# A change to a kernel

A Trainium2 kernel in Tile for eight cores. Each change is traced through the code before it is run; then its result is given, and at the end why.

## The inputs

From the reference program:

~~~python
kernel_name = 'mk_adaln_ffn_d1_seqx_r2_ff45a4'
~~~

The reference program's inputs, by name, type and shape, before any split over the cores:

~~~text
x: bfloat16 [32, 128, 2048]
cond_128: bfloat16 [32, 128]
fside_S_0: bfloat16 [128]
L0_cond_weight: bfloat16 [128, 32, 9]
L0_cond_c_weight: bfloat16 [128, 128]
L0_ffn_gate: bfloat16 [8, 16]
L0_ffn_kernel: bfloat16 [2048, 2048]
L0_ffn_bias: bfloat16 [2048]
L0_ffn_lora_A: bfloat16 [16, 32, 2048]
L0_ffn_lora_B: bfloat16 [16, 2048, 32]
L0_ffn_lora_A_shared: bfloat16 [32, 2048]
L0_ffn_lora_B_shared: bfloat16 [2048, 32]
~~~

## The kernel

This version passes the check below.

~~~python
from contextlib import ExitStack
from itertools import zip_longest
import ml_dtypes
import numpy as np
import concourse.bass as bass
import concourse.tile as tile
from concourse import mybir
from concourse.libnrt import PhysicalAddress, logical_to_physical_core_id
from concourse.masks import make_identity
from concourse.replica_groups import get_dma_mask_from_physical
BF16 = mybir.dt.bfloat16
F32 = mybir.dt.float32
ADD = mybir.AluOpType.add
MULT = mybir.AluOpType.mult
ENG = mybir.EngineType
GROUPS = [list(range(8))]
def input_shard_spec():
    every = ("core_a", "core_b", "hbm")
    return {
        "x": (every, None, None),
        "cond_128": (every, None),
        "L0_ffn_lora_A": (None, every, None),
        "L0_ffn_lora_B": (None, every, None),
    }
def _route(arm):
    rank = arm.logical % 8
    first = arm.logical - rank
    phys = [logical_to_physical_core_id(first + r, arm.node_id_4) for r in range(8)]
    pa = PhysicalAddress.from_phys(phys[0], node_id=arm.node_id_4)
    return rank, pa, [get_dma_mask_from_physical(p, phys[0]) for p in phys]
def kernel(tc, ins, outs):
    nc = tc.nc
    x = ins["x"]
    out = outs[0]
    NB, L, CB = 4, 2048, 4
    diag = np.zeros((128, 16), np.float32)
    for p in range(128):
        diag[p, p % 8] = 1.0
        diag[p, 8 + p // 64 * 4 + p % 4] = 1.0
    diag_d = nc.inline_tensor(diag, name="lora_diag")
    spread = np.zeros((16, 256), np.float32)
    for a in range(16):
        spread[a, 8 * a : 8 * a + 8] = 1.0
        for h in range(2):
            spread[a, 128 + 64 * h + 4 * a : 132 + 64 * h + 4 * a] = 1.0
    spread_d = nc.inline_tensor(spread.astype(ml_dtypes.bfloat16), name="lora_spread")
    with (
        ExitStack() as stack,
        tc.sbuf_pool(name="keep", bufs=1) as keep,
        tc.sbuf_pool(name="wpool", bufs=CB) as wpool,
        tc.tile_pool(name="dramp", bufs=1, space=bass.MemoryType.DRAM) as dramp,
    ):
        x_nat = keep.tile([128, NB, L], BF16, name="x_nat")
        hT = keep.tile([128, 16, NB * 128], BF16, name="hT")
        AT = keep.tile([128, 16, 2, 32], BF16, name="AT")
        BT = keep.tile([128, L], BF16, name="BT")
        AxT = keep.tile([128, 2, 128], BF16, name="AxT")
        biasB = keep.tile([128, L], BF16, name="biasB")
        kern = ins["L0_ffn_kernel"][:, :].rearrange("(B b i) m -> b B i m", B=4, b=128)
        wt = [None] * CB
        def load_w(cb, eng, dst):
            loads = [
                eng.dma_start(out=dst[:, B], in_=kern[:, B, :, cb * 512 : (cb + 1) * 512]) for B in range(4)
            ]
            return loads[0]
        def prefetch_w(cb, after):
            wt[cb] = wpool.tile([128, 4, 4, 512], BF16, name="wt")
            first = load_w(cb, nc.sync, wt[cb])
            tc.add_manual_dep(
                first.ins, after.ins.name,
                mybir.DependencyInfo(mybir.DependencyClass.Sync, mybir.DependencyReason.DATA),
                reason="other transfers go first",
            )
        pmain = stack.enter_context(tc.psum_pool(name="pmain", bufs=4))
        ps1 = stack.enter_context(tc.psum_pool(name="ps1", bufs=4))
        def new_acc():
            return pmain.tile([128, 512], F32, name="pm")
        def main_mm(ps, cb, n, k0, k1, lo=0, hi=512, start=False, stop=False):
            mms = [
                nc.tensor.matmul(
                    ps[:, lo:hi],
                    lhsT=hT[:, kt, n * 128 : (n + 1) * 128],
                    rhs=wt[cb][:, kt // 4, 3 - kt % 4, lo:hi],
                    start=start and kt == k0,
                    stop=stop and kt == k1 - 1,
                )
                for kt in range(k0, k1)
            ]
            return mms[0]
        def low_rank(cb, accs, start, stop):
            for ps, n, lo, hi in accs:
                rows = slice(64 * (n % 2), 64 * (n % 2) + 64)
                nc.tensor.matmul(
                    ps[:, lo:hi],
                    lhsT=AxT[rows, n // 2, :],
                    rhs=BT[rows, cb * 512 + lo : cb * 512 + hi],
                    start=start,
                    stop=stop,
                )
        def add_bias(cb, n):
            cols = slice(cb * 512, (cb + 1) * 512)
            nc.vector.tensor_tensor(out=x_nat[:, n, cols], in0=x_nat[:, n, cols], in1=biasB[:, cols], op=ADD)
        def add_x(ps, cb, n, lo=0, hi=512):
            xs = x_nat[:, n, cb * 512 + lo : cb * 512 + hi]
            nc.vector.tensor_tensor(out=xs, in0=ps[:, lo:hi], in1=xs, op=ADD)
        ready = [None] * (CB + 1)
        def prepare(cb):
            if cb == CB:
                return
            accs = []
            for i, (_, n, lo, hi) in enumerate([p for p in pieces if p[0] == cb]):
                ps = (
                    ps1.tile([128, 512], F32, name="ps") if i % 2 else pmain.tile([128, 512], F32, name="pm")
                )
                accs.append((ps, n, lo, hi))
            even = [a for a in accs if a[1] % 2 == 0]
            odd = [a for a in accs if a[1] % 2 == 1]
            order = [a for pair in zip_longest(odd, even) for a in pair if a is not None]
            low_rank(cb, order, True, False)
            ready[cb] = accs
        split = {(CB - 1, n): [0, 256, 512] for n in range(1, NB)}
        pieces = []
        for cb in range(CB):
            for n in range(NB):
                at = split.get((cb, n), [0, 512])
                pieces += [(cb, n, lo, hi) for lo, hi in zip(at, at[1:])]
        units = [(*p, 0, 128) for p in pieces[:-1]] + [(*pieces[-1], r, r + 32) for r in range(0, 128, 32)]
        ov = out[:, :, :].rearrange("(r n) o m -> n o r m", n=NB)
        def deliver(cc, sems, land0, land1, part, late):
            for arm in tc.SwitchCoreId([ENG.Pool, ENG.SP, ENG.Activation], n=256):
                rank, pa, masks = _route(arm)
                if rank == 0:
                    cc.wait_entry_barrier(synchronizes=[land0[:], land1[:]])
                    each = sum(m.bit_count() for m in masks[1:])
                for u, (cb, n, lo, hi, p0, p1) in enumerate(part):
                    land, t = (land0, n) if cb == 0 else (land1, (cb - 1) * NB + n)
                    sem = sems[u]
                    cols = slice(cb * 512 + lo, cb * 512 + hi)
                    if rank != 0:
                        cc.remote_dma(
                            land[p0:p1, t, rank - 1, lo:hi],
                            x_nat[p0:p1, n, cols],
                            remote_sem=sem,
                            pid=pa.pnc,
                            routing_id=pa.rid,
                            dma_engine_mask=masks[rank],
                        )
                        continue
                    left = len(part) - u
                    store = nc.gpsimd if left > late else (nc.scalar if left % 2 else nc.sync)
                    if p0 == 0:
                        nc.gpsimd.dma_start(out=ov[n][:, 0, cols], in_=x_nat[:, n, cols])
                    cc.wait_inc(sem, each, acquire=[land[p0:p1, t, :, lo:hi]])
                    store.dma_start(out=ov[n][p0:p1, 1:8, cols], in_=land[p0:p1, t, :, lo:hi])
        def compute(cb):
            for i, (ps, n, lo, hi) in enumerate(ready[cb]):
                if lo == 0:
                    add_bias(cb, n)
                half = 8 if i == len(ready[cb]) - 1 else 16
                main_mm(ps, cb, n, 0, half, lo, hi, stop=half == 16)
                if half < 16:
                    prepare(cb + 1)
                    main_mm(ps, cb, n, half, 16, lo, hi, stop=True)
                add_x(ps, cb, n, lo, hi)
        with (
            tc.sbuf_pool(name="p1", bufs=1) as p1,
            ExitStack() as open_here,
        ):
            open_here.enter_context(
                tc.manual_schedule(engines={ENG.PE, ENG.Activation, ENG.DVE, ENG.SP, ENG.Pool})
            )
            XS = 1056
            w_sb = p1.tile([128, 32, 9], BF16, name="w_sb")
            nc.sync.dma_start(out=w_sb[:], in_=ins["L0_cond_weight"][:, :, :])
            nc.scalar.dma_start(out=x_nat[:, 0, 0:XS], in_=x[0, :, 0:XS])
            nc.sync.dma_start(out=x_nat[:, 0, XS:], in_=x[0, :, XS:])
            cw_sb = p1.tile([128, 128], BF16, name="cw_sb")
            nc.sync.dma_start(out=cw_sb[:], in_=ins["L0_cond_c_weight"][:, :])
            cond = p1.tile([NB, 128], BF16, name="cond")
            nc.sync.dma_start(out=cond[:], in_=ins["cond_128"][:, :])
            biasr = p1.tile([128, 128], BF16, name="biasr")
            nc.vector.memset(biasr[:], 0.0)
            nc.sync.dma_start(out=biasr[0:1, :], in_=ins["fside_S_0"][:].rearrange("(u o) -> u o", u=1))
            dummy = p1.tile([128, 512], BF16, name="dummy")
            nc.vector.memset(dummy[:], 0.0)
            warm = p1.tile([1, 8], F32, name="warm")
            nc.vector.memset(warm[:], 0.0)
            nc.scalar.copy(out=warm[:], in_=warm[:])
            ident = keep.tile([128, 128], BF16, name="ident")
            make_identity(nc, ident[:])
            w4 = p1.tile([128, 12, 4, 32], BF16, name="w4")
            nc.vector.memset(w4[:], 0.0)
            ones = p1.tile([128, 128], BF16, name="ones")
            nc.vector.memset(ones[:], 1.0)
            X4 = p1.tile([128, NB, 4, 514], BF16, name="X4")
            nc.vector.memset(X4[:, :, :, 0:1], 0.0)
            nc.vector.memset(X4[:, :, :, 513:514], 0.0)
            nc.sync.dma_start(out=x_nat[:, 1, :], in_=x[1, :, :])
            wt[0] = wpool.tile([128, 4, 4, 512], BF16, name="wt")
            load_w(0, nc.sync, wt[0])
            rb = p1.tile([128, 1024], BF16, name="rb")
            nc.sync.dma_start(
                out=rb[:], in_=ins["L0_ffn_lora_B"][:, :, :].rearrange("a (v w) r -> (a v) (w r)", v=8)
            )
            ra = p1.tile([128, 1024], BF16, name="ra")
            la = ins["L0_ffn_lora_A"][:, :, :].rearrange("a r l -> (a r) l")
            for h in range(2):
                nc.sync.dma_start(out=ra[64 * h : 64 * h + 64, :], in_=la[:, 1024 * h : 1024 * h + 1024])
            nc.sync.dma_start(out=x_nat[:, 2, :], in_=x[2, :, :])
            sa = p1.tile([128, 512], BF16, name="sa")
            for B in range(4):
                nc.sync.dma_start(
                    out=sa[32 * B : 32 * B + 32, :], in_=ins["L0_ffn_lora_A_shared"][:, 512 * B : 512 * B + 512]
                )
            sb = p1.tile([128, 16, 32], BF16, name="sb")
            nc.sync.dma_start(
                out=sb[:], in_=ins["L0_ffn_lora_B_shared"][:, :].rearrange("(p c) r -> p c r", c=16)
            )
            nc.sync.dma_start(out=x_nat[:, 3, :], in_=x[3, :, :])
            nc.sync.dma_start(
                out=biasB[:],
                in_=ins["L0_ffn_bias"][:].rearrange("(u o) -> u o", u=1).broadcast_to([128, L]),
            )
            g16 = p1.tile([16, 8], BF16, name="g16")
            nc.gpsimd.dma_start(out=g16[:], in_=ins["L0_ffn_gate"][:, :].rearrange("b a -> a b"))
            spr = p1.tile([16, 256], BF16, name="spr")
            nc.gpsimd.dma_start(out=spr[:], in_=spread_d[:, :])
            dg = p1.tile([128, 16], F32, name="dg")
            nc.gpsimd.dma_start(out=dg[:], in_=diag_d[:, :])
            pd = ps1.tile([128, 512], F32, name="ps")
            for _ in range(5):
                nc.tensor.matmul(pd[:], lhsT=dummy[:, 0:128], rhs=dummy[:], start=True, stop=True)
            for j, put in enumerate(
                [nc.vector.tensor_copy, nc.vector.tensor_copy, nc.scalar.copy, nc.gpsimd.tensor_copy]
            ):
                put(out=w4[:, 3 - j : 12 - j, j, :], in_=w_sb[:].rearrange("p c k -> p k c"))
            T = p1.tile([128, 12, 128], BF16, name="T")
            for q in range(3):
                pst = ps1.tile([128, 4, 128], F32, name="ps")
                for s in range(4):
                    nc.tensor.matmul(pst[:, s, :], lhsT=w4[:, 4 * q + s, :, :], rhs=ident[:], start=True, stop=True)
                nc.scalar.copy(out=T[:, 4 * q : 4 * q + 4, :], in_=pst[:])
            pcw = ps1.tile([128, 128], F32, name="ps")
            nc.tensor.matmul(pcw[:], lhsT=cw_sb[:], rhs=ident[:], start=True, stop=True)
            cwT = p1.tile([128, 128], BF16, name="cwT")
            nc.scalar.copy(out=cwT[:], in_=pcw[:])
            pcd = ps1.tile([128, NB], F32, name="ps")
            nc.tensor.matmul(pcd[:], lhsT=cond[:], rhs=ident[0:NB, 0:NB], start=True, stop=True)
            condB = p1.tile([128, NB, 128], BF16, name="condB")
            nc.scalar.copy(
                out=condB[:], in_=pcd[:].rearrange("p (n u) -> p n u", u=1).broadcast_to([128, NB, 128])
            )
            def spread_x(n, who, lo=0, hi=L):
                for g in range(4):
                    for j in range(4):
                        e = who[4 * g + j]
                        dst = X4[32 * j : 32 * j + 32, n, g, 1 + lo // 4 : 1 + hi // 4]
                        src = x_nat[32 * g : 32 * g + 32, n, lo:hi].rearrange("p (b j) -> p j b", j=4)[:, j, :]
                        if e == "v":
                            nc.vector.tensor_copy(out=dst, in_=src)
                        elif e == "p":
                            nc.gpsimd.tensor_copy(out=dst, in_=src)
                        else:
                            nc.scalar.copy(out=dst, in_=src)
            def conv_mm(n, B):
                ps = ps1.tile([128, 4, 128], F32, name="ps")
                for g in range(4):
                    for d in range(3):
                        lo = 128 * B + d
                        last = nc.tensor.matmul(
                            ps[:, :, 32 * g : 32 * g + 32],
                            lhsT=X4[:, n, g, lo : lo + 128],
                            rhs=T[:, 4 * d : 4 * d + 4, 32 * g : 32 * g + 32],
                            start=d == 0,
                            stop=d == 2,
                        )
                return ps, last
            def conv_out(n, B, ps):
                nc.vector.tensor_tensor(
                    out=hT[:, 4 * B : 4 * B + 4, n * 128 : (n + 1) * 128],
                    in0=ps[:],
                    in1=cb_sb[:, n : n + 1, :].broadcast_to([128, 4, 128]),
                    op=ADD,
                )
            def conv(n):
                for B in range(4):
                    ps, last = conv_mm(n, B)
                    conv_out(n, B, ps)
                return last
            spread_x(0, "vvpvvpvpvvpvpvvp", 0, XS)
            c0 = [conv_mm(0, 0)[0]]
            pcb = ps1.tile([128, NB, 128], F32, name="ps")
            nc.tensor.matmul(
                pcb[:], lhsT=ones[:],
                rhs=biasr[:].rearrange("p (u o) -> p u o", u=1).broadcast_to([128, NB, 128]),
                start=True, stop=False,
            )
            for n in range(NB):
                nc.tensor.matmul(pcb[:, n, :], lhsT=condB[:, n, :], rhs=cwT[:], start=False, stop=n == NB - 1)
            cb_sb = p1.tile([128, NB, 128], F32, name="cb_sb")
            spread_x(0, "vpvavpvavpvavpva", XS, L)
            nc.scalar.copy(out=cb_sb[:], in_=pcb[:])
            c0.append(conv_mm(0, 1)[0])
            for B in range(2):
                conv_out(0, B, c0[B])
            for B in range(2, 4):
                conv_out(0, B, conv_mm(0, B)[0])
            acc = [None] * NB
            acc[0] = new_acc()
            main_mm(acc[0], 0, 0, 0, 8, start=True)
            pg = ps1.tile([128, 2, 8], F32, name="ps")
            for h in range(2):
                nc.tensor.matmul(
                    pg[:, h], lhsT=spr[:, 128 * h : 128 * h + 128], rhs=g16[:], start=True, stop=True
                )
            GBA = p1.tile([128, 2, 8, 8], BF16, name="GBA")
            main_mm(acc[0], 0, 0, 8, 12)
            spread_x(1, "papvapavpapvpapv")
            for h in range(2):
                nc.vector.tensor_tensor(
                    out=GBA[:, h],
                    in0=pg[:, h].rearrange("p (b u) -> p b u", u=1).broadcast_to([128, 8, 8]),
                    in1=dg[:, 8 * h : 8 * h + 8].rearrange("p (u v) -> p u v", u=1).broadcast_to([128, 8, 8]),
                    op=MULT,
                )
            conv(1)
            a2a_in = p1.tile([128, 8, 128], BF16, name="a2a_in")
            a2a_out = p1.tile([128, 8, 128], BF16, name="a2a_out")
            plb = ps1.tile([128, 8, 8, 8], F32, name="ps")
            for k in range(8):
                nc.tensor.matmul(
                    plb[:, k], lhsT=rb[:, 128 * k : 128 * k + 128], rhs=GBA[:, 0], start=True, stop=True
                )
            nc.scalar.copy(
                out=a2a_in[:, :, 64:128].rearrange("p b (v k) -> p k b v", k=8), in_=plb[:]
            )
            pla = ps1.tile([128, 8, 8, 8], F32, name="ps")
            rav = ra[:].rearrange("p (B b i) -> p B i b", B=2, i=4)
            for m in range(8):
                nc.tensor.matmul(
                    pla[:, m], lhsT=rav[:, m // 4, 3 - m % 4, :], rhs=GBA[:, 1], start=True, stop=True
                )
            nc.scalar.copy(
                out=a2a_in[:, :, 0:64].rearrange("p b (m q) -> p m b q", q=8), in_=pla[:]
            )
            with tc.collective(replica_groups=GROUPS, shared_outs=[a2a_out[:]], sems=1) as cc:
                inc = cc.remote_dma_broadcast_einops(
                    a2a_out[:], a2a_in[:], remote_sem=cc.sems[0], rearrange="R P S F -> S P R F"
                )
                cc.wait_inc(cc.sems[0], inc, acquire=[a2a_out[:]])
            main_mm(acc[0], 0, 0, 12, 16)
            psa = ps1.tile([128, 4, 128], F32, name="ps")
            sav = sa[:].rearrange("p (b i) -> p i b", i=4)
            for i in range(4):
                nc.tensor.matmul(psa[:, i], lhsT=sav[:, 3 - i, :], rhs=ident[:], start=True, stop=True)
            nc.scalar.copy(
                out=AT[:, :, 1, :].rearrange("p (B i) r -> p i B r", i=4),
                in_=psa[:].rearrange("p i (B r) -> p i B r", B=4),
            )
            psB = ps1.tile([128, 4, 128], F32, name="ps")
            for q in range(4):
                nc.tensor.matmul(psB[:, q], lhsT=sb[:, 4 * q : 4 * q + 4, :], rhs=ident[:], start=True, stop=True)
            BTs = BT[32:64, :].rearrange("r (p q c) -> r c q p", q=4, c=4)
            for c in range(4):
                nc.scalar.copy(out=BTs[:, c], in_=psB[32 * c : 32 * c + 32])
            nc.sync.dma_start(out=BT[96:128, :], in_=BT[32:64, :])
            spread_x(2, "vvpavpvapvpavpva")
            acc[1] = new_acc()
            first_mm = main_mm(acc[1], 0, 1, 0, 16, start=True)
            for cb in (1, 2):
                prefetch_w(cb, first_mm)
            spread_x(3, "vpavpavpavpavpav")
            for h in range(2):
                nc.vector.tensor_copy(
                    out=AT[:, 8 * h : 8 * h + 8, 0, :].rearrange("p m (s r) -> p s m r", s=8),
                    in_=a2a_out[:, :, 0:64].rearrange("p s (m h r) -> p h s m r", h=2, r=4)[:, h],
                )
            for r0 in (0, 64):
                BTo = BT[r0 : r0 + 32, :].rearrange("r (s f w) -> r w s f", s=8, w=4)
                for w in range(4):
                    nc.vector.tensor_copy(out=BTo[:, w], in_=a2a_out[32 * w : 32 * w + 32, :, 64:128])
            Ax = keep.tile([128, NB, 64], BF16, name="Ax")
            def ax_mm(n0):
                pax = ps1.tile([128, 2, 64], F32, name="ps")
                for n in range(2):
                    for kt in range(16):
                        nc.tensor.matmul(
                            pax[:, n, :], lhsT=hT[:, kt, (n0 + n) * 128 : (n0 + n + 1) * 128], rhs=AT[:, kt],
                            start=kt == 0, stop=kt == 15,
                        )
                nc.vector.tensor_copy(out=Ax[:, n0 : n0 + 2], in_=pax[:])
            def ax_t(n0):
                paT = ps1.tile([128, 128], F32, name="ps")
                for n in range(2):
                    nc.tensor.matmul(
                        paT[64 * n : 64 * n + 64, :], lhsT=Ax[:, n0 + n, :], rhs=ident[:], start=True, stop=True
                    )
                nc.scalar.copy(out=AxT[:, n0 // 2, :], in_=paT[:])
            ax_mm(0)
            for n in range(2):
                add_bias(0, n)
            for B in range(4):
                ps, _ = conv_mm(2, B)
                conv_out(2, B, ps)
                if B == 1:
                    ax_t(0)
            for B in range(4):
                ps, _ = conv_mm(3, B)
                conv_out(3, B, ps)
                if B == 0:
                    low_rank(0, [(acc[n], n, 0, 512) for n in range(2)], False, True)
                    for n in range(2):
                        add_x(acc[n], 0, n)
        with tc.sbuf_pool(name="landp", bufs=1) as landp:
            land0 = dramp.tile([128, NB, 7, 512], BF16, name="land0")
            land1 = landp.tile([128, (CB - 1) * NB, 7, 512], BF16, name="land1")
            with tc.collective(replica_groups=GROUPS, shared_outs=[land0[:], land1[:]], sems=len(units)) as cc:
                with tc.manual_schedule(engines={ENG.PE, ENG.DVE, ENG.SP, ENG.Pool, ENG.Activation}):
                    ax_mm(2)
                    acc[2] = new_acc()
                    first_mm = main_mm(acc[2], 0, 2, 0, 4, start=True)
                    prefetch_w(3, first_mm)
                    ax_t(2)
                    for n in range(2, NB):
                        add_bias(0, n)
                    main_mm(acc[2], 0, 2, 4, 8)
                    acc[3] = new_acc()
                    low_rank(0, [(acc[3], 3, 0, 512)], True, False)
                    low_rank(0, [(acc[2], 2, 0, 512)], False, False)
                    prepare(1)
                    main_mm(acc[2], 0, 2, 8, 16, stop=True)
                    add_x(acc[2], 0, 2)
                    main_mm(acc[3], 0, 3, 0, 16, stop=True)
                    add_x(acc[3], 0, 3)
                    for cb in range(1, CB):
                        compute(cb)
                    deliver(cc, cc.sems, land0, land1, units, 7)
~~~

## The check

Each version is built for the chip and then run in the instruction-level simulator with its race detector on. The run must end, and the outputs must be finite and agree with the reference within bounds. A version can fail by a data race, a semaphore race, a deadlock, NaN or inf, wrong values, a read of memory that it has not written, or a refusal by the build. The simulator fills memory that was never written with NaN and refuses most reads of bytes that still belong to an earlier tile. Tile gives a tile its slot at its first write; tiles of one tag take their slots in the order in which the code first writes them, while other ready work may be reordered; a deadlock over slots is found when the kernel is built.

## Change 1, to the kernel above

~~~diff
--- before.py
+++ after.py
@@ -118,47 +118,66 @@
             order = [a for pair in zip_longest(odd, even) for a in pair if a is not None]
             low_rank(cb, order, True, False)
             ready[cb] = accs
-        split = {(CB - 1, n): [0, 256, 512] for n in range(1, NB)}
         pieces = []
         for cb in range(CB):
             for n in range(NB):
-                at = split.get((cb, n), [0, 512])
+                at = [0, 256, 512] if cb == CB - 1 and n > 0 else [0, 512]
                 pieces += [(cb, n, lo, hi) for lo, hi in zip(at, at[1:])]
-        units = [(*p, 0, 128) for p in pieces[:-1]] + [(*pieces[-1], r, r + 32) for r in range(0, 128, 32)]
+        group = {0: 4, 1: 2, 2: 1, 3: 1}
+        units = []
+        for p in pieces[:-1]:
+            if not units or units[-1][0][0] != p[0] or len(units[-1]) == group[p[0]]:
+                units.append([])
+            cb, n, lo, hi = p
+            if cb == CB - 1 and hi - lo == 512:
+                units[-1].append((cb, n, 0, 256, 0, 128))
+                units.append([(cb, n, 256, 512, 0, 128)])
+                continue
+            units[-1].append((*p, 0, 128))
+        units += [[(*pieces[-1], r, r + 32)] for r in range(0, 128, 32)]
         ov = out[:, :, :].rearrange("(r n) o m -> n o r m", n=NB)
-        def deliver(cc, sems, land0, land1, part, late):
+        def deliver(cc, sems, land0, land1, late):
+            def landing(cb, n):
+                return (land0, n) if cb == 0 else (land1, (cb - 1) * NB + n)
             for arm in tc.SwitchCoreId([ENG.Pool, ENG.SP, ENG.Activation], n=256):
                 rank, pa, masks = _route(arm)
                 if rank == 0:
                     cc.wait_entry_barrier(synchronizes=[land0[:], land1[:]])
                     each = sum(m.bit_count() for m in masks[1:])
-                for u, (cb, n, lo, hi, p0, p1) in enumerate(part):
-                    land, t = (land0, n) if cb == 0 else (land1, (cb - 1) * NB + n)
-                    sem = sems[u]
-                    cols = slice(cb * 512 + lo, cb * 512 + hi)
+                for u, unit in enumerate(units):
                     if rank != 0:
-                        cc.remote_dma(
-                            land[p0:p1, t, rank - 1, lo:hi],
-                            x_nat[p0:p1, n, cols],
-                            remote_sem=sem,
-                            pid=pa.pnc,
-                            routing_id=pa.rid,
-                            dma_engine_mask=masks[rank],
-                        )
+                        for cb, n, lo, hi, p0, p1 in unit:
+                            land, t = landing(cb, n)
+                            cc.remote_dma(
+                                land[p0:p1, t, rank - 1, lo:hi],
+                                x_nat[p0:p1, n, cb * 512 + lo : cb * 512 + hi],
+                                remote_sem=sems[u],
+                                pid=pa.pnc,
+                                routing_id=pa.rid,
+                                dma_engine_mask=masks[rank],
+                            )
                         continue
-                    left = len(part) - u
+                    left = len(units) - u
                     store = nc.gpsimd if left > late else (nc.scalar if left % 2 else nc.sync)
-                    if p0 == 0:
-                        nc.gpsimd.dma_start(out=ov[n][:, 0, cols], in_=x_nat[:, n, cols])
-                    cc.wait_inc(sem, each, acquire=[land[p0:p1, t, :, lo:hi]])
-                    store.dma_start(out=ov[n][p0:p1, 1:8, cols], in_=land[p0:p1, t, :, lo:hi])
+                    for cb, n, lo, hi, p0, p1 in unit:
+                        cols = slice(cb * 512 + lo, cb * 512 + hi)
+                        if p0 == 0:
+                            nc.gpsimd.dma_start(out=ov[n][:, 0, cols], in_=x_nat[:, n, cols])
+                    got = []
+                    for cb, n, lo, hi, p0, p1 in unit:
+                        land, t = landing(cb, n)
+                        got.append(land[p0:p1, t, :, lo:hi])
+                    cc.wait_inc(sems[u], each * len(unit), acquire=got)
+                    for (cb, n, lo, hi, p0, p1), src in zip(unit, got):
+                        store.dma_start(out=ov[n][p0:p1, 1:8, cb * 512 + lo : cb * 512 + hi], in_=src)
         def compute(cb):
             for i, (ps, n, lo, hi) in enumerate(ready[cb]):
                 if lo == 0:
                     add_bias(cb, n)
-                half = 8 if i == len(ready[cb]) - 1 else 16
+                last = i == len(ready[cb]) - 1
+                half = 8 if last else 16
                 main_mm(ps, cb, n, 0, half, lo, hi, stop=half == 16)
-                if half < 16:
+                if last:
                     prepare(cb + 1)
                     main_mm(ps, cb, n, half, 16, lo, hi, stop=True)
                 add_x(ps, cb, n, lo, hi)
@@ -434,4 +453,4 @@
                     add_x(acc[3], 0, 3)
                     for cb in range(1, CB):
                         compute(cb)
-                    deliver(cc, cc.sems, land0, land1, units, 7)
+                    deliver(cc, cc.sems, land0, land1, 8)
~~~

### Trace

1. The hunks in diff order.
 - `split` goes, and `at` is computed inline in the `pieces` loop.
 - `group` and a loop build `units` as a list of lists of 6-tuples.
 - `deliver` loses `part` and gains `landing`. Semaphores `sems[u]` now serve a whole unit, `wait_inc` takes `each * len(unit)` and a list `got`, and the own-row stores of a unit come before its wait.
 - `compute` names `last`.
 - The call passes `late` = 8 without `units`.
 - Buffers touched are `x_nat`, `land0`, `land1` and `out`. No pool, tag, PSUM tile or tile shape changes.

2. Pieces. The old dict held keys (3,1), (3,2), (3,3) with [0,256,512]; the new condition `cb == CB - 1 and n > 0` selects the same keys. So cb 0 to 2 give 4 pieces each (12), and cb 3 gives (3,0,0,512) and six halves, 19 in all. `prepare` filters this list by `p[0] == cb`, so the PSUM tiles and their tag order are as before: four for cb 1 and 2, seven for cb 3. `split` has no other use in the printed code.

3. The units loop, run by hand over `pieces[:-1]`, which is 18 pieces.
 - First trip: `not units` is true, so [] is appended and (0,0,0,512,0,128) goes in. The next three find the cb equal and lengths 1, 2, 3 against 4, so they join. Unit 0 has 4 parts.
 - (1,0): the cb differs, so there is a new unit. (1,1) joins; (1,2) finds length 2 and opens another; (1,3) joins. Units 1 and 2 have 2 parts each.
 - cb 2: four units of one part, units 3 to 6.
 - (3,0,0,512): a new unit, then the special branch puts (3,0,0,256) in unit 7, appends unit 8 with (3,0,256,512), and continues.
 - (3,1,0,256): `units[-1][0][0]` is 3 and length 1 equals group 1, so unit 9. Then (3,1,hi) is 10, (3,2,lo) 11, (3,2,hi) 12, (3,3,lo) 13.
 - The last piece (3,3,256,512) gives units 14 to 17 by 32 partitions.
 That is 18 units. `units[-1][0]` is never read on an empty list, since each appended [] is filled in the same trip. `sems=len(units)` gives 18 semaphores and `u` runs 0 to 17.

4. Coverage. Is any column of the output left out or sent twice? For cb 0 to 2 each (cb, n) has 512 columns and 128 rows once. For (3,0) the halves 0:256 and 256:512 are disjoint. The halves of n = 1, 2 and the low half of n = 3 follow, and the last half is cut into rows 0:32, 32:64, 64:96, 96:128. Landing slots are `(cb-1)*NB+n`: 0 for (1,0), 8 for (3,0), 11 for (3,3), inside the 12 of `land1`; cb 0 takes `land0` slot n. `rank - 1` is 0 to 6 in a dimension of 7. The regions are disjoint and every byte is written once.

5. Senders. `x_nat[p0:p1, n, cb*512+lo : cb*512+hi]` is read by `remote_dma`. For (3,0) the two reads of 256 columns follow one `add_x` that wrote all 512, because piece (3,0) is still computed whole in `compute`. Both reads come later in program order than that write, and Tile orders reads after writes by access, so neither gets an early value. Shapes agree on both sides: [128,256] into [128,256] at slot 8. No later code writes `x_nat`.

6. Semaphore counts. Can the wait of unit 0 be met while something is still in flight? Each sender issues four `remote_dma`s on `sems[0]`, each counted as its mask's set bits, and `each` sums ranks 1 to 7. Total arrivals are exactly 4·each, and the wait asks for `each * 4`. The Trainium skill's DMA page warns that two DMAs in flight sharing one semaphore make an intermediate value ambiguous, because early engine completions of one fill the count of another. Here the only wait on that semaphore is for the sum of all, so no subset reaches it. Unit 1 asks 2·each with two parts; unit 17 asks 1·each with one. No semaphore is used by two units, as `u` indexes both sides in the same order. A semaphore race does not follow.

7. `acquire=got`. For unit 0 `got` holds four views of `land0`, one per n; for units 1 and 2 two of `land1`; the rest hold one. The argument was a list before, and `synchronizes` takes two entries. The stores read precisely these views through `zip(unit, got)`, so each store's source is among the acquired bytes and matches its own tuple.

8. Rank 0's order. Own stores for unit 0 on the Pool queue wait for `add_x(acc[3], 0, 3)`, then the wait, then four stores. Could this close a cycle across cores? Senders need their own compute, the all-to-all's data and the entry barrier, and rank 0's part in these comes before its first `wait_inc` in `deliver`. Rank 0's compute is written before `deliver` and its PE and DVE instructions do not wait on stores. Nothing a sender waits for lies behind `wait_inc` on rank 0, so delays stay delays.

9. Store queues. `left = 18 - u`; `left > 8` holds for u 0 to 9, on gpsimd. u = 10 has left 8, so sync; 11 scalar; and so on alternating to 17, left 1, scalar. These three engines are in the switch list. No cast or transpose is in the stores: bf16 to bf16, where plain copies are legal for any of them. Source [128,7,512], [128,7,256] or, in units 14 to 17, [32,7,256] matches `ov[n][p0:p1, 1:8, ...]`.

10. Descriptors. A store of 128·7 = 896 runs spreads over the engines, far below the 65,535 per engine that the skill's DMA page gives for SP and Activation. On Pool, four of them follow one wait in unit 0. Each is the same size as the passing version's store, and the bytes of Pool's landing stores drop slightly, from 12 full blocks, one more full block and two halves, to 12 full and three halves, still 15 stores. How far the ring holds back issue is not in the printed lines.

11. Own rows. `p0 == 0` holds for every part through unit 14, and for units 15 to 17 not, so the last half's 128 rows are stored once at r = 0. Those go to row 0 of `r`, while the landed stores go to 1:8; no overlap in `out`.

12. `compute`. `last` is true exactly where `half` is 8, so the condition is equivalent. The name is local and does not touch `last` in `conv_mm`. Top-level rebinding of `cb, n, lo, hi` reaches no helper, since each takes these as parameters or binds them.

13. Weighing. The riskiest new access is rank 0's store of the four `land0` parts after one wait; `cc.wait_inc(sems[u], each * len(unit), acquire=got)` closes it with the full count. What remains is how the builder treats several acquired views or several sends per semaphore, which no printed line forbids. The forecast is a pass.

Verdict before the run: it passes the check (chance of passing: 85 in 100).

### Result

The version passed the check.

## Why change 1 passed

A near version deadlocked:

~~~text
concourse.bass_interp.DeadlockException: Deadlock detected!
Tile ps_921 (needed by I-931, InstMatmult from kernel.py::93) is waiting for a slot of tag 'ps' (without tag= or offset=, a tile's tag is its name) of pool 'ps1' (bufs=4); all of that tag's slots are held by ps_839, ps_917, ps_919, ps_923.
If the tiles on a line above must be live at the same time, raise bufs= for their tag or give some of them another tag.
Core 0, ins I-932, InstMatmult from kernel.py::80 deadlocked waiting for instruction I-931, InstMatmult from kernel.py::93 to start in instruction I-932
[cut]
~~~

From that version to this one:

~~~diff
--- before.py
+++ after.py
@@ -121,6 +121,7 @@
         pieces = []
         for cb in range(CB):
-            at = [0, 512] if cb < CB - 1 else [0, 256, 512]
-            pieces += [(cb, n, lo, hi) for n in range(NB) for lo, hi in zip(at, at[1:])]
+            for n in range(NB):
+                at = [0, 256, 512] if cb == CB - 1 and n > 0 else [0, 512]
+                pieces += [(cb, n, lo, hi) for lo, hi in zip(at, at[1:])]
         group = {0: 4, 1: 2, 2: 1, 3: 1}
         units = []
@@ -128,4 +129,9 @@
             if not units or units[-1][0][0] != p[0] or len(units[-1]) == group[p[0]]:
                 units.append([])
+            cb, n, lo, hi = p
+            if cb == CB - 1 and hi - lo == 512:
+                units[-1].append((cb, n, 0, 256, 0, 128))
+                units.append([(cb, n, 256, 512, 0, 128)])
+                continue
             units[-1].append((*p, 0, 128))
         units += [[(*pieces[-1], r, r + 32)] for r in range(0, 128, 32)]
@@ -170,9 +176,4 @@
                     add_bias(cb, n)
                 last = i == len(ready[cb]) - 1
-                if last and cb == CB - 1:
-                    for at in range(lo, hi, 128):
-                        main_mm(ps, cb, n, 0, 16, at, at + 128, stop=True)
-                        add_x(ps, cb, n, at, at + 128)
-                    return
                 half = 8 if last else 16
                 main_mm(ps, cb, n, 0, half, lo, hi, stop=half == 16)
~~~

The change could most easily have broken at the slot count when `prepare(3)` runs inside `compute(2)`. The last piece of block 2 has `i` = 3, so its accumulator is a `ps` tile, still held halfway: `prepare(cb + 1)` is issued before `main_mm(ps, cb, n, half, 16, lo, hi, stop=True)`. Of the four `ps1` slots, three are left.

The line `at = [0, 256, 512] if cb == CB - 1 and n > 0 else [0, 512]` gives block 3 seven pieces, hence three odd `i` and three `ps` tiles: 1 + 3 = 4. The four `pm` tiles also fit, since the earlier block 2 accumulators are freed by `add_x`. The original `split` gave the same seven.

The near version halved `n` = 0 too: eight pieces, four `ps` tiles. `order` writes them for `i` = 3, 1, 7, 5, which suits ps_919, ps_917, ps_923, ps_921; ps_839 is the block 2 tile, the only other `ps` tile that the code still holds there. I-931, the last `low_rank` matmul, waits for its slot. I-932, the first matmul of block 2's second half, waits behind it, and the `add_x` that would free ps_839 needs that half. Two rules decide together: a slot is taken at first write, stated under the check, and `tc.manual_schedule` with `ENG.PE` keeps PE's instructions in the order written, so that I-932 cannot go ahead of I-931; `bufs=4` comes from the code and the message. That deadlock gave no program.

The grouped count also holds: `each * len(unit)` is everything sent on `sems[u]`.

On a chip. No chip run of this version is shown, and a pass in the simulator leaves that open.

The trace in hindsight. The forecast was right. No step's conclusion is false, but step 8 lists the wait as if it stood on the Pool queue: `cc.wait_inc` by default only declares the count and holds no engine, and it is the landing stores, as readers of the acquired views, that wait for it. Step 2 decided it, by showing that block 3 keeps seven pieces and that the PSUM tiles and their order are unchanged; it stopped short of counting `ps` slots against `bufs=4` with block 2's last accumulator still held, which is the real risk. Step 6 closed the grouped semaphores by the full sum. Recounted and right: 18 units, and Pool landing stores of 12 full blocks and three halves. Steps 10 and 13 left descriptor-ring hold-back and several acquired views or sends per semaphore open; the pass settles these for the simulator only.

To carry over. When a change to a split alters how many accumulators a prefetching helper opens, count per tag the tiles it first writes plus those still held by an unfinished accumulation whose remaining matmuls are issued later on the same engine, against `bufs`.
